# A change to a kernel

A Trainium2 kernel in raw Bass. Each change is traced through the code before it is run; then its result is given, and at the end why.

## The inputs

From the reference program:

~~~python
kernel_name = 'mk_decoder_preln_d1_seqx_r4_25f238'
~~~

The reference program's inputs, by name, type and shape:

~~~text
x: float32 [16, 128, 512]
ctx_2048: float32 [16, 128, 512]
mask_BxS2_bk0: bool [16, 128]
L0_attn_Wq: float32 [512, 512]
L0_attn_bq: float32 [512]
L0_attn_Wk: float32 [512, 512]
L0_attn_bk: float32 [512]
L0_attn_Wv: float32 [512, 512]
L0_attn_bv: float32 [512]
L0_attn_Wo: float32 [512, 512]
L0_attn_bo: float32 [512]
L0_attn_alibi_slopes: float32 [16]
L0_ffn_gate_w: float32 [512, 1536]
L0_ffn_up_w: float32 [512, 1536]
L0_ffn_down_w: float32 [1536, 512]
L0_ffn_gate_scale: float32 [1536]
L0_ffn_up_scale: float32 [1536]
L0_ffn_down_scale: float32 [512]
~~~

## The kernel

This version passes the check below. Parts that the changes do not touch are left out, as marked.

~~~python
from contextlib import ExitStack
import concourse.bass as bass
from concourse import mybir
B, S, D, H, F = 16, 128, 512, 16, 1536
HD = D // H
P = 128
KT = D // P
GT = 4
G = B // GT
TG = GT * S
HG = H // 4
FT = F // P
EPS = 1e-5
CAP = 30.0
X_SCALE = float(D) ** -0.5
NEG = 1e30
UNBOUNDED = 3e38
EXPONENT_BITS = 0x7F800000
MIN_NORMAL = 2.0 ** -6
ROUNDER = 1.5 * 2.0 ** 20
TO_NAN = 3.4028234663852886e38 / 464.0
ALU = mybir.AluOpType
ACT = mybir.ActivationFunctionType
AX = mybir.AxisListType
# ... lines 25 to 45 left out
def before_slot(g, k):
    if is_now(g, G - 1) and k // 2 + 1 == HG:
        return []
    return [("QK"[k % 2], k // 2 + 1)]
def after_slot(k):
    return [("N", i) for i in range(GT)] if k == 2 * HG - 3 else []
def is_now(g, n):
    return isinstance(g, int) and g == n
def slot_items(g, k):
    if is_now(g, 0):
        return []
    return [(n, k - lag) for n, lag in (("RO", 4), ("PT", 3), ("XS", 2), ("T2", 1)) if 0 <= k - lag < GT]
FIRST_USES = len(attention_order(0))
LOOP_USES = len(attention_order(1))
NPB = 4
NSB = 2
BEFORE_WO = 2
NORM_AT = 9
LAST_USES = len(attention_order(G - 1))
assert LOOP_USES % NPB == 0 and 2 * FT % 8 == 0 and 2 * FT % (8 - NPB) == 0
Q_BUFS = 3
SLABS = 3 * HG
HEAD_SLABS = SLABS // 3
SLABS_AT = [range(HEAD_SLABS + k, HEAD_SLABS + k + 1) if k < SLABS - HEAD_SLABS else () for k in range(2 * HG)]
def build(nc, x, memT, mem, mask, wT, bq, bk, bv, bo, slopes, gate_w, up_w, down_w, gate_s, up_s, down_s, out):
    quantized = nc.dram_tensor("quantized", [FT, 3, P, 512], F32).ap()
    with ExitStack() as ctx:
        def sb(name, shape, dt, where=ctx):
            return where.enter_context(nc.sbuf_tensor(name, shape, dt))
        def sem(name):
            return ctx.enter_context(nc.semaphore(name))
        bank = [ctx.enter_context(nc.psum_tensor(f"bank{n}", [P, 512], F32)) for n in range(8)]
# ... lines 78 to 85 left out
        minus_half = sb("minus_half", [P, GT], F32)
        gate_c = sb("gate_c", [P, FT], F32)
        up_c = sb("up_c", [P, FT], F32)
        half_gate = sb("half_gate", [P, FT], F32)
        fuse_c = sb("fuse_c", [P, FT], F32)
        R_WO, R_XT, R_CT, R_END = 12288, 16384, 20480, 24576
        reduced = sb("reduced", [P, R_END], F32R)
# ... lines 93 to 99 left out
        cT_lo = reduced[:, R_CT + 2048:R_END].rearrange("p (k n) -> p k n", k=KT)
        gu_w = reduced[:, 0:12288].rearrange("p (f w k n) -> p f w k n", f=FT, w=2, k=KT)
        down_q = reduced[:, R_WO:R_WO + 6144].rearrange("p (f n) -> p f n", f=FT)
        FD = (R_XT - R_WO) // 512
        x3 = [(xT_hi, xT_lo)] + [(cT_hi, cT_lo)] * (G - 1)
        att = ExitStack()
        with att:
# ... lines 107 to 110 left out
            alibi = sb("alibi", [P, H, S], F32, att)
            q_w = sb("q_w", [P, Q_BUFS, 512], F32, att)
            q_m = sb("q_m", [P, 2, 512], F32, att)
            q_z = sb("q_z", [P, 512], F32, att)
# ... lines 115 to 135 left out
        with ffn:
            tanh_g = sb("tanh_g", [P, 2, TG], F32, ffn)
            silu2 = sb("silu2", [P, 2, TG], F32, ffn)
            fused = sb("fused", [P, 2, TG], F32, ffn)
            f_parts = sb("f_parts", [P, FT, 2, TG], F32R, ffn)
            f_hi, f_lo = f_parts[:, :, 0], f_parts[:, :, 1]
            y_sb = sb("y_sb", [P, 2, D], F32, ffn)
            down_c = sb("down_c", [P, D], F32, ffn)
        EARLY = 4 * (4 * TG + TG + GT * D + 4 * GT * S + H * S + 512 * (Q_BUFS + 3) + TG + 2 * D)
        LATE_SLICE = (EARLY - 3 * 2 * 4 * TG) // (2 * 4 * TG)
# ... lines 146 to 154 left out
        bn_done, var_ready, eps_added, rstd_ready, xn_ready = (
            sem("bn_done"), sem("var_ready"), sem("eps_added"), sem("rstd_ready"), sem("xn_ready"))
        proj_filled = [sem(f"proj_filled{n}") for n in range(NPB)]
        proj_drained = [sem(f"proj_drained{n}") for n in range(NPB)]
        xT_hi_ready, v_ready, k_ready, q_ready = (
# ... lines 160 to 168 left out
        xs_step, xs_ready, xs_exped, xs_weight, x2_added = (
            sem("xs_step"), sem("xs_ready"), sem("xs_exped"), sem("xs_weight"), sem("x2_added"))
        q_loaded = [sem(f"q_loaded{n}") for n in range(Q_BUFS)]
        q_stored = [sem(f"q_stored{n}") for n in range(Q_BUFS)]
        q_step, q_prepared, q_rounded, q_pool = sem("q_step"), sem("q_prepared"), sem("q_rounded"), sem("q_pool")
        gu_loaded = [sem(f"gu_loaded{n}") for n in range(FT)]
        down_loaded, down_late_loaded, down_c_loaded = sem("down_loaded"), sem("down_late_loaded"), sem("down_c_loaded")
        filled = [sem(f"filled{n}") for n in range(8)]
# ... lines 177 to 180 left out
        y_stored = [sem(f"y_stored{n}") for n in range(2)]
        def proj_use(item, g):
            if isinstance(g, int):
                n = uses_start(g) + attention_order(g).index(item)
                return n % NPB, n // NPB
            n = FIRST_USES + attention_order(1).index(item)
            return n % NPB, n // NPB + (g - 1) * (LOOP_USES // NPB)
        def uses_start(g):
            if g == 0:
                return 0
            return FIRST_USES + (min(g, G - 1) - 1) * LOOP_USES + (LAST_USES if g >= G else 0)
        def uses_before(b_, g):
            return (FIRST_USES + NPB - 1 - b_) // NPB + (g - 1) * (LOOP_USES // NPB)
        PROJ_END = 2 * (uses_start(G) + len(attention_order(G))) // NPB
        def epilogue_slot(f, slot):
            if 1 <= f - 3 < 2 * HG:
                slot(f - 3)
        def ffn_use(item, g):
            name, n = item
# ... lines 200 to 203 left out
                b_, u = n, 4 * (g - 1)
            elif name == "D":
                b_, u = GT + n, 4 * g
            else:
                at = 2 * n + "GU".index(name)
                b_, u = at % 8, 1 + 4 * (g - 1) + at // 8
            return b_, u + (0 if b_ < NPB else 2 * FT // (8 - NPB))
        def t3_use(g, i):
            return ffn_use(("T3", i), g)
        def gu_use(item, g):
            return ffn_use(item, g)
        def token_tile(g, i):
            if isinstance(g, int):
                return x_res[:, g * GT + i, :]
            return x_res[:, bass.ds(g * GT + i, 1), :].rearrange("p a n -> p (a n)")
        def next_group_tile(g, i):
            return token_tile(0 if is_now(g, G - 1) else g + 1, i)
        def wait_apart(e, semaphore, value):
            e.wait_ge(semaphore, value)
            if not isinstance(value, int):
                e.nop(nofuse=True)
        def wait_proj(e, item, g):
            b, n = proj_use(item, g)
            e.wait_ge(proj_filled[b], n + 1)
            return proj_bank[b]
        def proj_sem(item, g):
            return proj_drained[proj_use(item, g)[0]]
        block = ctx.enter_context(nc.Block())
        @block.sync
        def _(sp):
            x_t = x.rearrange("b s d -> s b d")
            for i in range(GT):
                sp.dma_start(x_res[:, i, :], x_t[:, i, :]).then_inc(x_first_loaded[i], 16)
            for m in (2, 0, 1, 3):
                sp.dma_start(raw[m].rearrange("p (k n) -> p k n", k=KT),
                             wT[m].rearrange("(k p) n -> p k n", p=P)).then_inc(raw_loaded[m], 16)
            for dst, src in ((bq_c[:], bq), (bk_c[:], bk), (gate_c[:], gate_s), (up_c[:], up_s),
                             (slope_b[:], slopes.partition_broadcast(P)), (bv_b[:], bv.partition_broadcast(P)),
                             (bo_b[:], bo.partition_broadcast(P)),
                             (mask_u8[:].rearrange("p b s -> p (b s)"), mask.partition_broadcast(P))):
                sp.dma_start(dst, src).then_inc(params_loaded, 16)
            sp.wait_ge(w_lo_made, 3)
            sp.dma_start(x_res[:, GT:B, :], x_t[:, GT:B, :]).then_inc(x_rest_loaded, 16)
            def quantize_slab(g, hg, c):
                n = 3 * hg + c
                f = (g - 1) * HG + hg
                src = (gate_w, up_w)[c].rearrange("(k p) (f m) -> f p k m", p=P, m=P) if c < 2 else \
                    down_w.rearrange("(f p) n -> f p n", p=P)
                dst = q_w[:, n % Q_BUFS, :]
                if n >= Q_BUFS:
                    wait_apart(sp, q_stored[n % Q_BUFS], 16 * (n // Q_BUFS) + (g - 1) * (16 * SLABS // Q_BUFS))
                if c < 2:
                    dst = dst.rearrange("p (k m) -> p k m", k=KT)
                    sp.dma_start(dst, src[bass.ds(f, 1)].rearrange("a p k m -> p (a k) m"))\
                        .then_inc(q_loaded[n % Q_BUFS], 16)
                else:
                    sp.dma_start(dst, src[bass.ds(f, 1)].rearrange("a p n -> p (a n)"))\
                        .then_inc(q_loaded[n % Q_BUFS], 16)
            def store_slab(g, hg, c):
                n = 3 * hg + c
                f = (g - 1) * HG + hg
                wait_apart(sp, q_rounded, n + 1 + (g - 1) * 12)
                sp.dma_start(quantized[bass.ds(f, 1), c].rearrange("a p n -> p (a n)"), q_w[:, n % Q_BUFS, :])\
                    .then_inc(q_stored[n % Q_BUFS], 16)
            def load_memT(g, i):
                b = (g - 1) * GT + i
                n = i % 2
                if i >= 2:
                    bk_, u = proj_use(("XS", i - 2), g)
                    wait_apart(sp, proj_filled[bk_], u + 1)
                sp.dma_start(memT_sb[:, n], memT[bass.ds(b, 1)].rearrange("a (k p) m -> p (a k) m", p=P))\
                    .then_inc(memT_loaded[n], 16)
            def load_mem(g, i):
                b = (g - 1) * GT + i
                n = i % 2
                if i >= 2:
                    bk_, u = proj_use(("RO", i - 2), g)
                    wait_apart(sp, proj_filled[bk_], u + 1)
                sp.dma_start(mem_sb[:, n], mem[bass.ds(b, 1)].rearrange("a m d -> m (a d)"))\
                    .then_inc(mem_loaded[n], 16)
            def iteration(g):
                between = {Q_BUFS - 1: [(load_memT, 0), (load_mem, 0), (load_memT, 1), (load_mem, 1)],
                           8: [(load_memT, 2)], 9: [(load_memT, 3)], 10: [(load_mem, 2)], 11: [(load_mem, 3)]}
                slabs = [(hg, c) for hg in range(HG) for c in range(3)]
                for n, (hg, c) in enumerate(slabs):
                    if n >= Q_BUFS:
                        store_slab(g, *slabs[n - Q_BUFS])
                    quantize_slab(g, hg, c)
                    for load, i in between.get(n, []):
                        load(g, i)
                for slab in slabs[-Q_BUFS:]:
                    store_slab(g, *slab)
                for i in (2, 3):
                    bk_, u = proj_use(("RO", i), g)
                    wait_apart(sp, proj_filled[bk_], u + 1)
                for n in range(Q_BUFS):
                    wait_apart(sp, q_stored[n], g * (16 * SLABS // Q_BUFS))
            with sp.Fori(1, G - 1) as g:
                iteration(g)
            iteration(G - 1)
            for i in range(2):
                load_memT(G, i)
                load_mem(G, i)
            b_, u = proj_use(("K", HG - 1), G - 1)
            sp.wait_ge(proj_filled[b_], u + 1)
            between = {7: [(load_memT, 2), (load_memT, 3)], 10: [(load_mem, 2), (load_mem, 3)]}
            for f in range(FT):
                for load, i in between.get(f, []):
                    load(G, i)
                sp.dma_start(gu_w[:, f].rearrange("p w k n -> p w (k n)").bitcast(F32),
                             quantized[f, 0:2].rearrange("w p n -> p w n")).then_inc(gu_loaded[f], 16)
            b_, u = proj_use(("WO", GT - 1), G)
            sp.wait_ge(proj_filled[b_], u + 1)
            sp.dma_start(down_q[:, 0:FD].bitcast(F32), quantized[0:FD, 2].rearrange("f p n -> p f n"))\
                .then_inc(down_loaded, 16)
            b_, u = gu_use(("U", FT - 1), 0)
            sp.wait_ge(filled[b_], u + 1)
            sp.dma_start(down_q[:, FD:].bitcast(F32), quantized[FD:, 2].rearrange("f p n -> p f n"))\
                .then_inc(down_late_loaded, 16)
            for i in (2, 3):
                b_, u = proj_use(("RO", i), G)
                sp.wait_ge(proj_drained[b_], 2 * (u + 1))
            sp.dma_start(down_c[:], down_s.partition_broadcast(P)).then_inc(down_c_loaded, 16)
            def store_out(g):
                for i in range(GT):
                    wait_apart(sp, y_ready, i + 1 + g * GT)
                    sp.dma_start(out[bass.ds(g * GT + i, 1)].rearrange("a s d -> s (a d)"), y_sb[:, i % 2, :])\
                        .then_inc(y_stored[i % 2], 16)
            with sp.Fori(0, G) as g:
                store_out(g)
            sp.wait_ge(y_stored[0], 16 * B // 2)
            sp.wait_ge(y_stored[1], 16 * B // 2)
        @block.gpsimd
        def _(pool):
            pool.memset(identity[:], 0.0).then_inc(consts_made, 1)
            pool.memset(ones[:], 1.0).then_inc(consts_made, 1)
            pool.memset(minus_half[:], -0.5).then_inc(consts_made, 1)
            pool.iota(rel[:], pattern=[[-1, S]], base=0, channel_multiplier=1,
                      allow_small_or_imprecise_dtypes=True).then_inc(rel_made, 1)
            pool.memset(qbd[:], 0.0).then_inc(qbd_zeroed, 1)
            pool.wait_ge(consts_made, 3)
            pool.affine_select(out=identity[:], in_=identity[:], compare_op=ALU.not_equal, fill=1.0,
                               base=0, pattern=[[-1, P]], channel_multiplier=1).then_inc(identity_made, 1)
            def norm_scale(n):
                wait_apart(pool, var_ready, n * GT + GT)
                pool.tensor_scalar(var_eps[:], mv[:, :, 1], EPS, 1.0, ALU.add, ALU.mult).then_inc(eps_added, 1)
                pool.wait_ge(eps_added, n + 1)
                pool.tensor_tensor(rstd[:], var_eps[:], minus_half[:], ALU.pow).then_inc(rstd_ready, 1)
            def low_part(g, hg):
                m = g * HG + hg
                pool.wait_ge(ctx_hi, m + 1)
                pool.tensor_tensor(cT_lo[:, hg, :], ctxT[:], cT_hi[:, hg, :].bitcast(F32), ALU.subtract)\
                    .then_inc(ctx_lo, 1)
            def causal(g, hg):
                for i in range(GT):
                    wait_apart(pool, exped, (g * HG + hg) * GT + i + 1)
                    pool.affine_select(out=probs[:, i], in_=probs[:, i], compare_op=ALU.is_ge, fill=0.0,
                                       base=0, pattern=[[0, 4], [1, S]], channel_multiplier=-1).then_inc(masked, 1)
            def round_slab(g, n):
                w, m = q_w[:, n % Q_BUFS, :], q_m[:, n % 2, :]
                at = (g - 1) * SLABS + n
                pool.wait_ge(q_prepared, 2 * at + 2)
                pool.tensor_tensor(w, w, m, ALU.add).then_inc(q_pool, 1)
                pool.wait_ge(q_pool, at + 1)
                pool.tensor_tensor(w, w, m, ALU.subtract).then_inc(q_rounded, 1)
            def rounds(g, slabs):
                if not is_now(g, 0):
                    for n in slabs:
                        round_slab(g, n)
            def add_bo(g, tiles=range(GT)):
                for i in tiles:
                    wait_apart(pool, xn_ready, (GT if is_now(g, 0) else 2 * g * GT))
                    pool.tensor_tensor(token_tile(g, i), token_tile(g, i), bo_b[:], ALU.add).then_inc(bo_added, 1)
            def heads(g):
                for hg in range(HG):
                    if is_now(g, 0) and hg == 1:
                        add_bo(0)
                    causal(g, hg)
                    if hg > 0:
                        low_part(g, hg - 1)
                    rounds(g, SLABS_AT[2 * hg])
                    rounds(g, SLABS_AT[2 * hg + 1])
                    if hg == 1:
                        norm_scale(2 * g + 1)
            norm_scale(0)
            pool.wait_ge(params_loaded, 16 * 8)
            heads(0)
            def iteration(g):
                low_part(g - 1, HG - 1)
                rounds(g, (0, 1))
                add_bo(g)
                rounds(g, (2, 3))
                norm_scale(2 * g)
                heads(g)
            with pool.Fori(1, G - 1) as g:
                iteration(g)
            iteration(G - 1)
            low_part(G - 1, HG - 1)
            def ffn_lows(g):
                for f in range(FT):
                    if is_now(g, 0) and f == BEFORE_WO:
                        norm_scale(2 * G)
                    if is_now(g, 0) and f == NORM_AT:
                        norm_scale(2 * G + 1)
                    pool.wait_ge(f_hi_ready, g * FT + f + 1)
                    pool.tensor_tensor(f_lo[:, f, :], fused[:, f % 2, :], f_hi[:, f, :].bitcast(F32),
                                       ALU.subtract).then_inc(f_lo_ready, 1)
            ffn_lows(0)
            with pool.Fori(1, G - 1) as g:
                norm_scale(g + 2 * G + 1)
                ffn_lows(g)
            ffn_lows(G - 1)
        @block.scalar
        def _(act):
            def weight_high(m):
                act.wait_ge(raw_loaded[m], 16)
                dst = w_hi[:, m] if m < 3 else wo_hi
                act.activation(dst.rearrange("p k n -> p (k n)"), raw[m], ACT.Copy).then_inc(w_hi_made, 1)
            def x_high(name, i, g):
                src = wait_proj(act, (name, i), g)
                act.activation(xT_hi[:, :, i * S:(i + 1) * S], src[:].rearrange("p (k s) -> p k s", k=KT),
                               ACT.Copy).then_inc(xT_hi_ready, 1)
            def k_out(g, hg):
                src = wait_proj(act, ("K", hg), g)
                act.activation(kT[:], src[:], ACT.Identity, bias=bk_c[:, hg % HG:hg % HG + 1])\
                    .then_inc(proj_sem(("K", hg), g), 2)
            def q_out(g, hg):
                src = wait_proj(act, ("Q", hg), g)
                if is_now(g, 0) and hg == 0:
                    act.wait_ge(qbd_zeroed, 1)
                    act.wait_ge(params_loaded, 16 * 8)
                for j in range(4):
                    rows = slice(HD * j, HD * (j + 1))
                    ins = act.activation(qbd[rows, j, :], src[rows, :], ACT.Identity, bias=bq_c[rows, hg % HG:hg % HG + 1])
                ins.then_inc(proj_sem(("Q", hg), g), 2)
            def softmax_terms(g, hg):
                def tanh(i):
                    act.wait_ge(biased, (g * HG + hg) * GT + i + 1)
                    act.activation(probs[:, i], probs[:, i], ACT.Tanh, scale=1.0 / (float(HD) ** 0.5 * CAP))\
                        .then_inc(tanhed, 1)
                def exp(i):
                    act.wait_ge(tanhed, (g * HG + hg) * GT + i + 1)
                    act.activation(probs[:, i], probs[:, i], ACT.Exp, scale=CAP).then_inc(exped, 1)
                tanh(0)
                for i in range(1, GT):
                    tanh(i)
                    exp(i - 1)
                exp(GT - 1)
            def context_high(g, hg):
                act.wait_ge(ctx_normed, g * HG + hg + 1)
                act.activation(cT_hi[:, hg, :], ctxT[:], ACT.Copy).then_inc(ctx_hi, 1)
            def slot(g, k):
                for name, i in slot_items(g, k):
                    n = i % 2
                    at = (g - 1) * GT + i
                    if name == "PT":
                        src = wait_proj(act, ("PT", i), g)
                        act.activation(x_pT[:, n, :], src[:, 0:S], ACT.Copy).then_inc(proj_sem(("PT", i), g), 2)
                    if name == "XS":
                        act.wait_ge(xs_ready, at + 1)
                        act.activation(x_sc[:, n, :], x_sc[:, n, :], ACT.Exp, bias=x_bias[:, n:n + 1],
                                       accum_out=x_den[:, n:n + 1]).then_inc(xs_exped, 1)
                    if name == "T2":
                        src = wait_proj(act, ("T2", i), g)
                        act.activation(x2T[:].rearrange("p k s -> p (k s)"), src[:], ACT.Copy)\
                            .then_inc(proj_sem(("T2", i), g), 2)
            def heads(g):
                for hg in range(HG):
                    softmax_terms(g, hg)
                    for k in (2 * hg, 2 * hg + 1):
                        for name, i in before_slot(g, k):
                            (q_out if name == "Q" else k_out)(g, i)
                        if k % 2 == 0 and hg > 0:
                            context_high(g, hg - 1)
                        slot(g, k)
                        for name, i in after_slot(k):
                            x_high(name, i, g)
            weight_high(2)
            for i in range(GT):
                x_high("T1", i, 0)
            for m in (0, 1, 3):
                weight_high(m)
            q_out(0, 0)
            k_out(0, 0)
            heads(0)
            with act.Fori(1, G - 1) as g:
                context_high(g - 1, HG - 1)
                heads(g)
            context_high(G - 2, HG - 1)
            heads(G - 1)
            context_high(G - 1, HG - 1)
            def x3_high(g):
                for i in range(GT):
                    bk_, u = t3_use(g, i)
                    act.wait_ge(filled[bk_], u + 1)
                    act.activation(cT_hi[:, :, i * S:(i + 1) * S], bank[bk_][:].rearrange("p (k s) -> p k s", k=KT),
                                   ACT.Copy).then_inc(x3_hi_ready, 1)
            def high(g, f):
                bk_, u = gu_use(("U", f), g)
                act.wait_ge(drained[bk_], 2 * (u + 1))
                if is_now(g, 0) and f == LATE_SLICE:
                    for b_ in range(NPB):
                        act.wait_ge(proj_drained[b_], PROJ_END)
                act.activation(f_hi[:, f, :], fused[:, f % 2, :], ACT.Copy).then_inc(f_hi_ready, 1)
            def gates(g):
                for f in range(FT):
                    bk_, u = gu_use(("G", f), g)
                    act.wait_ge(filled[bk_], u + 1)
                    act.activation(tanh_g[:, f % 2, :], bank[bk_][:], ACT.Tanh, scale=half_gate[:, f:f + 1])\
                        .then_inc(tanh_ready, 1)
                    if f >= 1:
                        high(g, f - 1)
                    if is_now(g, 0):
                        epilogue_slot(f, lambda k: slot(G, k))
                high(g, FT - 1)
            act.wait_ge(fuse_c_made, 3)
            gates(0)
            x3_high(1)
            with act.Fori(1, G - 1) as g:
                gates(g)
                x3_high(g + 1)
            gates(G - 1)
        @block.vector
        def _(dve):
            def norm_stats(n, i, tile):
                dve.bn_stats(bn[:, i, :], tile).then_inc(bn_done, 1)
            def norm_moments(n):
                for i in range(GT):
                    wait_apart(dve, bn_done, n * GT + i + 1)
                    dve.bn_aggr(mv[:, i, :], bn[:, i, :]).then_inc(var_ready, 1)
            def norm_apply(n, tile):
                dve.wait_ge(rstd_ready, n + 1)
                for i in range(GT):
                    dve.tensor_scalar(xn[:, i, :], tile(i), mv[:, i, 0:1], rstd[:, i:i + 1], ALU.subtract,
                                      ALU.mult).then_inc(xn_ready, 1)
            def norm(n, tile):
                for i in range(GT):
                    norm_stats(n, i, tile(i))
                norm_moments(n)
                norm_apply(n, tile)
            def x_low(name, i, g):
                b_, u = proj_use((name, i), g)
                dve.wait_ge(xT_hi_ready, GT * (g + (name == "N")) + i + 1)
                dve.tensor_tensor(xT_lo[:, :, i * S:(i + 1) * S], proj_bank[b_][:].rearrange("p (k s) -> p k s", k=KT),
                                  xT_hi[:, :, i * S:(i + 1) * S].bitcast(F32), ALU.subtract)\
                    .then_inc(proj_drained[b_], 2)
            def v_out(g, tiles=range(GT)):
                for i in tiles:
                    src = wait_proj(dve, ("V", i), g)
                    dve.tensor_tensor(v[:, i, :], src[:], bv_b[:], ALU.add).then_inc(proj_sem(("V", i), g), 2)
            def wo_out(g, tiles=range(GT)):
                for i in tiles:
                    src = wait_proj(dve, ("WO", i), g)
                    t = token_tile(g - 1, i)
                    dve.wait_ge(bo_added, (g - 1) * GT + i + 1)
                    dve.tensor_tensor(t, src[:], t, ALU.add).then_inc(proj_sem(("WO", i), g), 2)
                    b_, u = proj_use(("WO", i), g)
                    wait_apart(dve, proj_drained[b_], 2 * (u + 1))
                    if i < GT - 1 or is_now(g, G):
                        norm_stats(2 * g, i, t)
            def alibi_add(g, hg):
                m = g * HG + hg
                for i in range(GT):
                    dve.wait_ge(scores_filled, m * GT + i + 1)
                    dve.tensor_tensor(probs[:, i].rearrange("p j s -> p (j s)"), score_bank[i % NSB][:],
                                      alibi[:, 4 * hg:4 * hg + 4].rearrange("p j s -> p (j s)"), ALU.add)\
                        .then_inc(biased, 1)
            def normalize_context(g, hg):
                m = g * HG + hg
                dve.wait_ge(ctx_filled, m + 1)
                if not (is_now(g, 0) and hg == 0):
                    dve.wait_ge(ctx_lo, m)
                dve.reciprocal(ctxT[:], den_bank[:]).then_inc(recip_done, 1)
                dve.wait_ge(recip_done, m + 1)
                dve.tensor_tensor(ctxT[:], ctx_bank[:], ctxT[:], ALU.mult).then_inc(ctx_normed, 1)
            def masks(g):
                at = g - 1
                dve.tensor_copy(mask_cap[:], mask_u8[:, bass.ds(at * GT, GT), :]).then_inc(mask_step, 1)
                dve.wait_ge(mask_step, 1 + at)
                dve.tensor_reduce(valid[:], mask_cap[:], AX.X, ALU.max).then_inc(mask_ready, 1)
                wait_apart(dve, mask_ready, 2 * at + 1)
                dve.tensor_scalar(mask_cap[:], mask_cap[:], UNBOUNDED, -NEG, ALU.mult, ALU.add).then_inc(mask_ready, 1)
            def slot(g, k):
                for name, i in slot_items(g, k):
                    n = i % 2
                    at = (g - 1) * GT + i
                    if name == "XS":
                        src = wait_proj(dve, ("XS", i), g)
                        dve.wait_ge(mask_ready, 2 * g)
                        dve.scalar_tensor_tensor(x_sc[:, n, :], src[:, 0:S], X_SCALE, mask_cap[:, i, :], ALU.mult,
                                                 ALU.min).then_inc(proj_sem(("XS", i), g), 2)
                        b_, u = proj_use(("XS", i), g)
                        dve.wait_ge(proj_drained[b_], 2 * (u + 1))
                        dve.tensor_reduce(x_bias[:, n:n + 1], x_sc[:, n, :], AX.X, ALU.max, negate=True)\
                            .then_inc(xs_ready, 1)
                    if name == "RO":
                        dve.wait_ge(xs_exped, at + 1)
                        dve.reciprocal(x_rec[:, n:n + 1], x_den[:, n:n + 1]).then_inc(xs_weight, 1)
                        dve.wait_ge(xs_weight, 2 * at + 1)
                        dve.tensor_tensor(x_w[:, n:n + 1], x_rec[:, n:n + 1], valid[:, i:i + 1], ALU.mult)\
                            .then_inc(xs_weight, 1)
                        dve.wait_ge(xs_weight, 2 * at + 2)
                        src = wait_proj(dve, ("RO", i), g)
                        t = token_tile(g - 1, i)
                        dve.scalar_tensor_tensor(t, src[:], x_w[:, n:n + 1], t, ALU.mult, ALU.add)\
                            .then_inc(proj_sem(("RO", i), g), 2)
            def prepare_slab(g, n):
                at = (g - 1) * SLABS + n
                w, m, z = q_w[:, n % Q_BUFS, :], q_m[:, n % 2, :], q_z[:]
                dve.wait_ge(q_loaded[n % Q_BUFS], 16 * (n // Q_BUFS + 1) + (g - 1) * (16 * SLABS // Q_BUFS))
                if n > 0:
                    dve.wait_ge(q_prepared, 2 * at)
# ... lines 616 to 622 left out
                dve.tensor_tensor(w, w, z, ALU.add).then_inc(q_prepared, 1)
            def prepares(g, slabs):
                if not is_now(g, 0):
                    for n in slabs:
                        prepare_slab(g, n)
            def heads(g):
                def next_tile(i):
                    return next_group_tile(g, i)
                for hg in range(HG):
                    alibi_add(g, hg)
                    if hg > 0:
                        normalize_context(g, hg - 1)
                    elif not is_now(g, 0):
                        norm_stats(2 * g, GT - 1, token_tile(g - 1, GT - 1))
                        norm_moments(2 * g)
                        norm_apply(2 * g, lambda i: token_tile(g - 1, i))
                    for k in (2 * hg, 2 * hg + 1):
                        slot(g, k)
                        prepares(g, SLABS_AT[k])
                        if k == 3:
# ... lines 643 to 647 left out
                        if k == GT:
                            if not is_now(g, 0):
                                wait_proj(dve, ("T2", GT - 1), g)
                            norm_apply(2 * g + 1, next_tile)
# ... lines 652 to 658 left out
            def weight_low(n, m):
                dve.wait_ge(w_hi_made, n + 1)
                hi, lo = (w_hi[:, m], w_lo[:, m]) if m < 3 else (wo_hi, wo_lo)
                dve.tensor_tensor(lo.rearrange("p k n -> p (k n)"), raw[m],
                                  hi.rearrange("p k n -> p (k n)").bitcast(F32), ALU.subtract)\
                    .then_inc(w_lo_made, 1)
# ... lines 665 to 683 left out
            def iteration(g):
                normalize_context(g - 1, HG - 1)
                v_out(g, (0, 1))
                prepares(g, (0,))
                v_out(g, (2,))
                prepares(g, (1,))
                v_out(g, (3,))
                prepares(g, (2,))
                masks(g)
                wo_out(g, (0, 1))
                prepares(g, (3,))
                wo_out(g, (2, 3))
                heads(g)
# ... lines 697 to 701 left out
            def x3_low(g):
                for i in range(GT):
                    bk_, u = t3_use(g, i)
                    dve.wait_ge(x3_hi_ready, (g - 1) * GT + i + 1)
                    dve.tensor_tensor(cT_lo[:, :, i * S:(i + 1) * S], bank[bk_][:].rearrange("p (k s) -> p k s", k=KT),
                                      cT_hi[:, :, i * S:(i + 1) * S].bitcast(F32), ALU.subtract)\
                        .then_inc(drained[bk_], 2)
            def fuse(g, slices=range(FT)):
                for f in slices:
                    at = g * FT + f
                    bg, ug = gu_use(("G", f), g)
                    bu, uu = gu_use(("U", f), g)
# ... lines 714 to 722 left out
                    if is_now(g, 0):
                        if f == BEFORE_WO:
                            norm_apply(2 * G, lambda i: token_tile(G - 1, i))
                        epilogue_slot(f, lambda k: slot(G, k))
                        if f == NORM_AT - 1:
                            for i in range(GT):
# ... lines 729 to 733 left out
            def y_out(g):
                dve.wait_ge(down_c_loaded, 16)
                for i in range(GT):
# ... lines 737 to 739 left out
                    if i >= 2:
                        dve.wait_ge(y_stored[i % 2], 16 * (i // 2) + g * 32)
                    elif not is_now(g, 0):
                        dve.wait_ge(y_stored[i % 2], g * 32)
                    dve.tensor_tensor(y_sb[:, i % 2, :], bank[bk_][:], down_c[:], ALU.mult).then_inc(drained[bk_], 2)
# ... lines 745 to 749 left out
            norm_moments(2 * G)
            fuse(0, range(BEFORE_WO, FT))
            x3_low(1)
            y_out(0)
# ... lines 754 to 761 left out
        def _(pe):
            def take(item, g):
                b_, u = proj_use(item, g)
                if not (is_now(g, 0) and u == 0):
                    pe.wait_ge(proj_drained[b_], 2 * u)
                return proj_bank[b_], proj_filled[b_]
            def transposes(dst, n, i):
                pe.wait_ge(xn_ready, n * GT + i + 1)
                for k in range(KT):
                    ins = pe.transpose(dst[:, k * S:(k + 1) * S], xn[:, i, k * P:(k + 1) * P], identity[:])
                return ins
            def t1(name, i, g, n):
                dst, done = take((name, i), g)
                transposes(dst, n, i).then_inc(done, 1)
            def products(dst, pairs):
                for n, (stationary, moving) in enumerate(pairs):
                    ins = pe.matmul(dst, stationary, moving, start=(n == 0), stop=(n == len(pairs) - 1))
                return ins
            def v_proj(g):
                if is_now(g, 0):
                    for b_ in range(NPB):
                        pe.wait_ge(proj_drained[b_], 2 * GT // NPB)
                for i in range(GT):
                    dst, done = take(("V", i), g)
                    t = slice(i * S, (i + 1) * S)
                    products(dst[:], [p for k in range(KT) for p in (
                        (xT_hi[:, k, t], w_hi[:, 2, k]), (xT_hi[:, k, t], w_lo[:, 2, k]),
                        (xT_lo[:, k, t], w_hi[:, 2, k]))]).then_inc(done, 1)
            def wo_proj(g):
                pe.wait_ge(ctx_lo, g * HG)
                for i in range(GT):
                    dst, done = take(("WO", i), g)
                    t = slice(i * S, (i + 1) * S)
                    products(dst[:], [p for k in range(KT) for p in (
                        (cT_hi[:, k, t], wo_hi[:, k]), (cT_hi[:, k, t], wo_lo[:, k]),
                        (cT_lo[:, k, t], wo_hi[:, k]))]).then_inc(done, 1)
            def qk_proj(g, name, hg):
                m = "QK".index(name)
                dst, done = take((name, hg), g)
                n = slice(hg % HG * P, (hg % HG + 1) * P)
                products(dst[:], [p for k in range(KT) for p in (
                    (w_hi[:, m, k, n], xT_hi[:, k]), (w_hi[:, m, k, n], xT_lo[:, k]),
                    (w_lo[:, m, k, n], xT_hi[:, k]))]).then_inc(done, 1)
            def scores(g, hg):
                m = g * HG + hg
                if hg == 0 and not is_now(g, 0):
                    for b_ in range(NPB):
                        pe.wait_ge(proj_drained[b_], 2 * uses_before(b_, g))
                else:
                    for name in ("Q", "K"):
                        b_, u = proj_use((name, hg), g)
                        pe.wait_ge(proj_drained[b_], 2 * (u + 1))
                for i in range(GT):
                    t = slice(i * S, (i + 1) * S)
                    if not (is_now(g, 0) and hg == 0 and i < NSB):
                        pe.wait_ge(biased, m * GT - NSB + i + 1)
                    pe.matmul(score_bank[i % NSB][:], kT[:, t], qbd[:, :, t], start=True, stop=True)\
                        .then_inc(scores_filled, 1)
            def context(g, hg):
                m = g * HG + hg
                if not (is_now(g, 0) and hg == 0):
                    pe.wait_ge(ctx_normed, m)
                if hg == 0:
                    b_, u = proj_use(("V", GT - 1), g)
                    pe.wait_ge(proj_drained[b_], 2 * (u + 1))
                    b_, u = proj_use(("V", GT - 2), g)
                    pe.wait_ge(proj_drained[b_], 2 * (u + 1))
                for i in range(GT):
# ... lines 830 to 838 left out
                ins.then_inc(ctx_filled, 1)
            def slot(g, k):
                for name, i in slot_items(g, k):
                    n = i % 2
                    dst, done = take((name, i), g)
                    if name == "T2":
                        transposes(dst, 2 * g, i).then_inc(done, 1)
                    if name == "XS":
                        b_, u = proj_use(("T2", i), g)
                        pe.wait_ge(proj_drained[b_], 2 * (u + 1))
                        pe.wait_ge(memT_loaded[n], 16 * (i // 2 + 1) + (g - 1) * 32)
                        products(dst[:, 0:S], [(x2T[:, k_, :], memT_sb[:, n, k_, :]) for k_ in range(KT)])\
                            .then_inc(done, 1)
                    if name == "PT":
                        pe.wait_ge(xs_exped, (g - 1) * GT + i + 1)
                        pe.transpose(dst[:, 0:S], x_sc[:, n, :], identity[:]).then_inc(done, 1)
                    if name == "RO":
                        b_, u = proj_use(("PT", i), g)
                        pe.wait_ge(proj_drained[b_], 2 * (u + 1))
                        pe.wait_ge(mem_loaded[n], 16 * (i // 2 + 1) + (g - 1) * 32)
                        pe.matmul(dst[:], x_pT[:, n, :], mem_sb[:, n, :], start=True, stop=True).then_inc(done, 1)
            def heads(g):
                for hg in range(HG):
                    scores(g, hg)
                    for k in (2 * hg, 2 * hg + 1):
                        for name, i in before_slot(g, k):
                            if i == HG and name == "Q":
                                for n in range(GT):
                                    b_, u = proj_use(("N", n), g)
                                    pe.wait_ge(proj_drained[b_], 2 * (u + 1))
                            qk_proj(g, name, i)
                        slot(g, k)
                        for name, i in after_slot(k):
                            t1(name, i, g, 2 * g + 1)
# ... lines 873 to 889 left out
            def ffn_take(bk_, u):
                if not (isinstance(u, int) and u == 0):
                    pe.wait_ge(drained[bk_], 2 * u)
                return bank[bk_]
            def t3(g):
                for i in range(GT):
                    bk_, u = t3_use(g, i)
                    dst = ffn_take(bk_, u)
                    transposes(dst, g + 2 * G, i).then_inc(filled[bk_], 1)
            def gate_up(g, slices=range(FT)):
                for i in range(GT if not is_now(g, 0) else 0):
                    bk_, u = t3_use(g, i)
                    pe.wait_ge(drained[bk_], 2 * (u + 1))
                if is_now(g, 0):
                    for i in range(GT):
                        b_, u = proj_use(("N", i), G - 1)
                        pe.wait_ge(proj_drained[b_], 2 * (u + 1))
                for f in slices:
                    pe.wait_ge(gu_loaded[f], 16)
                    if is_now(g, 0) and f == 0:
                        pe.wait_ge(biased, G * HG * GT)
                    if is_now(g, 0) and f == 1:
                        pe.wait_ge(ctx_normed, G * HG)
                    for w, name in ((0, "G"), (1, "U")):
                        bk_, u = gu_use((name, f), g)
                        dst = ffn_take(bk_, u)
                        products(dst[:], [(gu_w[:, f, w, k], part[:, k]) for k in range(KT) for part in x3[g if is_now(g, 0) else 1]])\
                            .then_inc(filled[bk_], 1)
                    if is_now(g, 0):
                        epilogue_slot(f, lambda k: slot(G, k))
            def down(g):
                for i in range(GT):
                    bk_, u = gu_use(("D", i), g)
                    dst = ffn_take(bk_, u)
                    t = slice(i * S, (i + 1) * S)
                    for f in range(FT):
                        if i == 0:
                            pe.wait_ge(f_lo_ready, g * FT + f + 1)
                        if is_now(g, 0) and i == 0 and f in (0, FD):
                            pe.wait_ge(down_loaded if f == 0 else down_late_loaded, 16)
                        for n, part in enumerate((f_hi, f_lo)):
                            ins = pe.matmul(dst[:], part[:, f, t], down_q[:, f], start=(f + n == 0),
                                            stop=(f + n == FT))
                    ins.then_inc(filled[bk_], 1)
            gate_up(0, range(BEFORE_WO))
            wo_proj(G)
            gate_up(0, range(BEFORE_WO, FT))
            for b_ in range(NPB):
                pe.wait_ge(proj_drained[b_], PROJ_END)
# ... lines 939 to 946 left out
def kernel(**inputs):
# ... lines 948 to 951 left out
    def per_partition(vector):
        return np.ascontiguousarray(vector.reshape(-1, P).T)
# ... lines 954 to 967 left out
    args = [nc.dram_tensor(k, v.shape, mybir.dt.from_np(v.dtype), kind="ExternalInput").ap()
            for k, v in arrays.items()]
    out = nc.dram_tensor("out", (B, S, D), F32, kind="ExternalOutput").ap()
# ... lines 971 to 974 left out
~~~

## The check

Each version is built for the chip and then run in the instruction-level simulator with its race detector on. The run must end, and the outputs must be finite and agree with the reference within bounds. A version can fail by a data race, a semaphore race, a deadlock, NaN or inf, wrong values, a read of memory that it has not written, or a refusal by the build. The simulator fills memory that was never written with NaN and refuses most reads of bytes that still belong to an earlier tile.

## Change 1, to the kernel above

~~~diff
--- before.py
+++ after.py
@@ -281,37 +281,51 @@
                     wait_apart(sp, proj_filled[bk_], u + 1)
                 sp.dma_start(mem_sb[:, n], mem[bass.ds(b, 1)].rearrange("a m d -> m (a d)"))\
                     .then_inc(mem_loaded[n], 16)
+            def load_gate_up(f):
+                sp.dma_start(gu_w[:, f].rearrange("p w k n -> p w (k n)").bitcast(F32),
+                             quantized[f, 0:2].rearrange("w p n -> p w n")).then_inc(gu_loaded[f], 16)
+            slabs = [(hg, c) for hg in range(HG) for c in range(3)]
             def iteration(g):
-                between = {Q_BUFS - 1: [(load_memT, 0), (load_mem, 0), (load_memT, 1), (load_mem, 1)],
+                between = {Q_BUFS: [(load_memT, 0), (load_mem, 0), (load_memT, 1), (load_mem, 1)],
                            8: [(load_memT, 2)], 9: [(load_memT, 3)], 10: [(load_mem, 2)], 11: [(load_mem, 3)]}
-                slabs = [(hg, c) for hg in range(HG) for c in range(3)]
-                for n, (hg, c) in enumerate(slabs):
-                    if n >= Q_BUFS:
-                        store_slab(g, *slabs[n - Q_BUFS])
-                    quantize_slab(g, hg, c)
-                    for load, i in between.get(n, []):
+                for n in range(Q_BUFS, SLABS):
+                    for load, i in between.get(n, []) if n == Q_BUFS else []:
                         load(g, i)
-                for slab in slabs[-Q_BUFS:]:
+                    store_slab(g, *slabs[n - Q_BUFS])
+                    quantize_slab(g, *slabs[n])
+                    for load, i in between.get(n, []) if n > Q_BUFS else []:
+                        load(g, i)
+                if is_now(g, G - 1):
+                    b_, u = proj_use(("K", HG - 1), g)
+                    sp.wait_ge(proj_filled[b_], u + 1)
+                for n, slab in enumerate(slabs[-Q_BUFS:]):
+                    if is_now(g, G - 1):
+                        for f in range(FT - HG)[3 * n:3 * n + 3]:
+                            load_gate_up(f)
                     store_slab(g, *slab)
+                for n in range(Q_BUFS):
+                    wait_apart(sp, q_stored[n], g * (16 * SLABS // Q_BUFS))
+                    if not is_now(g, G - 1):
+                        quantize_slab(g + 1, *slabs[n])
                 for i in (2, 3):
                     bk_, u = proj_use(("RO", i), g)
                     wait_apart(sp, proj_filled[bk_], u + 1)
-                for n in range(Q_BUFS):
-                    wait_apart(sp, q_stored[n], g * (16 * SLABS // Q_BUFS))
+            for slab in slabs[:Q_BUFS]:
+                quantize_slab(1, *slab)
             with sp.Fori(1, G - 1) as g:
                 iteration(g)
             iteration(G - 1)
             for i in range(2):
                 load_memT(G, i)
                 load_mem(G, i)
-            b_, u = proj_use(("K", HG - 1), G - 1)
-            sp.wait_ge(proj_filled[b_], u + 1)
-            between = {7: [(load_memT, 2), (load_memT, 3)], 10: [(load_mem, 2), (load_mem, 3)]}
-            for f in range(FT):
-                for load, i in between.get(f, []):
-                    load(G, i)
-                sp.dma_start(gu_w[:, f].rearrange("p w k n -> p w (k n)").bitcast(F32),
-                             quantized[f, 0:2].rearrange("w p n -> p w n")).then_inc(gu_loaded[f], 16)
+            load_gate_up(FT - 4)
+            load_gate_up(FT - 3)
+            load_memT(G, 2)
+            load_memT(G, 3)
+            load_gate_up(FT - 2)
+            load_gate_up(FT - 1)
+            load_mem(G, 2)
+            load_mem(G, 3)
             b_, u = proj_use(("WO", GT - 1), G)
             sp.wait_ge(proj_filled[b_], u + 1)
             sp.dma_start(down_q[:, 0:FD].bitcast(F32), quantized[0:FD, 2].rearrange("f p n -> p f n"))\
@@ -473,9 +487,9 @@
                     for k in (2 * hg, 2 * hg + 1):
                         for name, i in before_slot(g, k):
                             (q_out if name == "Q" else k_out)(g, i)
+                        slot(g, k)
                         if k % 2 == 0 and hg > 0:
                             context_high(g, hg - 1)
-                        slot(g, k)
                         for name, i in after_slot(k):
                             x_high(name, i, g)
             weight_high(2)
~~~

### Trace

1. Hunks in order.
 - SP gains `load_gate_up(f)`: `quantized` to `gu_w[:, f]`, `gu_loaded[f]`. `slabs` moves out of `iteration`.
 - SP `iteration`: slabs 0..2 are no longer loaded at its head. They are loaded for g=1 before the loop and for g+1 at the end of iteration g, touching `q_w` and `q_loaded`. The first mem loads are keyed at n=3.
 - SP `iteration(G - 1)`: a wait on K(3) goes in front of the last three stores, and gate/up loads 0..7 are split among them: 0..2, 3..5 and 6..7, one batch in front of each store. The RO waits move behind the `q_stored` waits.
 - SP epilogue: loads 8..11 are interleaved with memT and mem 2, 3 in a new order.
 - ACT `heads`: `slot(g, k)` moves ahead of `context_high(g, hg - 1)`.

2. Constants: G=4, GT=4, HG=4, FT=12, SLABS=12, Q_BUFS=3, HEAD_SLABS=4, so `SLABS_AT[k]` is slab 4+k for k=0..7. The loop `sp.Fori(1, G - 1)` has g=1, 2; g=3 is traced with an integer.

3. Does the prefetch overwrite a slab still in use? Slabs 9, 10, 11 sit in buffers 0, 1, 2. For each n, `wait_apart(sp, q_stored[n], g * (16 * SLABS // Q_BUFS))` waits for 64g, four stores per buffer per group, and only then does `quantize_slab(g + 1, *slabs[n])` write buffer n. At g=1 buffer 0 receives stores of slabs 0, 3, 6, 9, giving 64. The store follows `q_rounded`, which follows `q_prepared`, so DVE and Pool have finished with the buffer too. The Trainium skill's DMA page says a full increment means the data has landed, so that wait closes it.

4. Could `q_loaded` satisfy the wrong wait? DVE wants `16 * (n // Q_BUFS + 1) + (g - 1) * 64`: slab 9 of g=1 wants 64, slab 0 of g=2 wants 80. The increment from 64 to 80 is issued after slab 9 was stored, hence after its wait was met. One load per buffer is in flight at a time, and values climb 16, 32, 48, 64, 80.

5. Indices of the prefetch. Inside `quantize_slab`, f = (g+1-1)*4 + 0: g=1 gives 4, g=2 gives 8, inside 12 rows. With g=3, `if not is_now(g, G - 1)` suppresses it, and a runtime g makes `is_now` false, so both loop trips do prefetch. The inner n is 0..2, so its `q_stored` branch is skipped, which the wait just before replaces. For g=1 the three loads stand right before the loop, the same queue position as before.

6. Store/load order in the body. For n=3..11: store slab n-3, load slab n. At n=3 the four mem loads precede store 0, where they previously followed load 2; the sequence on SP is unchanged. At n=8, 9, 10, 11 the mem loads still follow the slab load. The list `slabs[-3:]` covers 9, 10, 11, so all twelve are stored once.

7. Are `memT_sb` and `mem_sb` protected across iterations? `load_memT(g, 0)` and the other three have no inner wait; their guard was the RO(2), RO(3) wait at the end of the preceding iteration. It still stands, only after the prefetch. RO(3) filled means XS(3) is done as well, since PE completes matmuls in order. The prefetch touches only `q_w`, so it does not need the guard.

8. Are `w_hi` and `w_lo` dead when `gu_w` is loaded early? `gu_w` is `reduced[:, 0:12288]`; `R_WO` starts at 12288, so wo, xT and cT are untouched. For g=3, `before_slot` returns nothing at k=6, 7; Q(3) and K(3) run at k=4 and 5, and V earlier. The moved wait `proj_filled[b_], u + 1` for K(3) is the same wait that guarded all these loads before. PE ends its matmuls in program order, so K(3) filled covers Q, K and V reads. The exact layout of the weights is in left-out lines, but the old version used the same K(3) guard.

9. Are rows 0..7 of `quantized` landed? Stores use f=(g-1)*4+hg: g=1 writes 0..3, g=2 writes 4..7. SP waited for `q_stored` 64 and then 128 on all three buffers before entering g=3. `range(8)[0:3]`, `[3:6]`, `[6:9]` give 0..2, 3..5, 6..7. Rows 8..11 are loaded after the g=3 waits for 192. Each f is loaded once with its own `gu_loaded[f]`.

10. Can the K(3) wait in front of stores 9..11 block PE from K(3)? PE reaches K(3) at k=5 after slots up to 4. XS(2) at k=4 needs memT 2, issued at n=8, after store 5; slab 5 is `SLABS_AT[1]`. Further, SP has already passed `load_mem(g, 3)`, which waits for RO(1) at k=5, later on PE than K(3). Thus K(3) is already filled by then, and no earlier work needs slabs 9..11 stored.

11. Epilogue order on SP: gu 8, 9; memT 2, 3; gu 10, 11; mem 2, 3. `epilogue_slot` runs k=f-3. memT 2 waits XS(0) at k=2, f=5; memT 3 waits XS(1) at f=6; both need only gu up to 6. XS(2) at f=7 takes memT 2, XS(3) at f=8 takes memT 3. mem 2 waits RO(0) at f=7, mem 3 waits RO(1) at f=8; RO(2) at f=9 and RO(3) at f=10 consume them. gu 10 and 11 are issued before those RO waits, so no cycle arises.

12. ACT reorder: does slot(g, 2hg) need anything from `context_high(g, hg - 1)`? The slot waits PT filled, `xs_ready`, T2 filled. DVE runs `normalize_context(g, hg - 1)` before its slot; that needs `ctx_lo` ≥ g*4+hg-1, whose last increment comes from context_high(hg-2), done by ACT in the previous head group. So DVE reaches its slot. PE's PT needs `xs_exped` from ACT slot k-1, and its XS needs T2 drained from ACT slot k-1; RO needs PT drained from k-1. All precede on ACT.

13. The Pool side of that reorder: `low_part(g, hg - 1)` now comes later and delays rounds 4+2hg, 5+2hg. At k=4, slot needs memT 2, slab 5, Pool hg=0. At k=6, RO(2) needs mem 2, which follows store 7, Pool hg=1. At k=2 only the first mem loads matter. RO(3) at k=7 needs mem 3 after store 8, Pool hg=2, whose low_part(1) needs ACT context_high(1) after slot(4), long past. `norm_scale(2g+1)` ends Pool hg=1 and feeds DVE `norm_apply` at k=4, after DVE's slot(4). No loop closes. Parts of DVE `heads`, `prepare_slab` and PE `heads` are left out; the printed waits show no reverse edge.

14. Data of the reorder: slot touches `x_pT`, `x_sc`, `x2T`; context_high reads `ctxT` and writes `cT_hi`. They are disjoint, and `ctxT` is kept until DVE's `ctx_lo` wait, so a later read is safe. For g=0 slots are empty.

15. Weighing: no fault found. The riskiest new access is the early write of `gu_w` over the attention weights in `iteration(G - 1)`, closed by the K(HG-1) `proj_filled` wait directly before it; next is the `q_w` prefetch, closed by the `q_stored` wait at 64g. The remaining risk is in left-out bank orders. The forecast is a pass.

Verdict before the run: it passes the check (chance of passing: 90 in 100).

### Result

The version passed the check.

## Why change 1 passed

A near version deadlocked:

~~~text
DeadlockException: Deadlock detected!
simulate(): machine quiescent with 21 timeline(s) still parked — deadlock:
  core 0 I-1540: parked on SemWait { wait: SyncWait { sync_type: semaphore, id: 189, ant_name: Some("filled6"), wait_mode: sem_ge_imm, wait_value: Some(2), wait_reg: None }, receive_overhead_ns: 8 }
  core 0 I-2801: parked on SemWait { wait: SyncWait { sync_type: semaphore, id: 200, ant_name: Some("tanh_ready"), wait_mode: sem_ge_imm, wait_value: Some(4), wait_reg: None }, receive_overhead_ns: 11 }
[cut]
~~~

From that version to this one:

~~~diff
--- before.py
+++ after.py
@@ -299,8 +299,8 @@
                     b_, u = proj_use(("K", HG - 1), g)
                     sp.wait_ge(proj_filled[b_], u + 1)
-                done = iter(range(FT - HG) if is_now(g, G - 1) else ())
                 for n, slab in enumerate(slabs[-Q_BUFS:]):
-                    for f in (done if n == Q_BUFS - 1 else [f for f, _ in zip(done, range(3))]):
-                        load_gate_up(f)
+                    if is_now(g, G - 1):
+                        for f in range(FT - HG)[3 * n:3 * n + 3]:
+                            load_gate_up(f)
                     store_slab(g, *slab)
                 for n in range(Q_BUFS):
~~~

The easiest place to break was the count of early gate/up loads. PE runs `pe.wait_ge(gu_loaded[f], 16)` for every f in 0..11, and each `gu_loaded[f]` is raised only by its own `load_gate_up(f)`. In the passing version `range(FT - HG)[3 * n:3 * n + 3]` gives 0..2, 3..5 and 6..7, and the tail adds 8..11: twelve loads, one each.

The near version drew from a shared iterator with `zip(done, range(3))`. By Python's rule, `zip` takes from `done` before it finds `range(3)` exhausted. The first pass keeps 0, 1, 2 and discards 3, the second keeps 4, 5, 6 and discards 7, and nothing is left for the last pass. `gu_loaded[3]` stays at 0.

The message fits: `tanh_ready` is awaited at 4, the tanh of f=3, and `filled6` at 2, likely that slice's gate product on bank 6. The bank formula for g=0 is partly left out, and the cut message does not show PE's own wait.

The K(3) `proj_filled` wait still guards the overwritten attention weights, and the `q_stored` wait at 64g guards the prefetch. Both are read from the code; only the run as a whole confirms them.

On a chip. No chip run of this version is shown, and a pass in the simulator leaves that open.

The trace in hindsight. The forecast was right. Step 9 decided it: its slices 0..2, 3..5, 6..7, with 8..11 after, supply every `gu_loaded[f]`, exactly what the near version missed.

Step 12 is false where it says of `ctx_lo` "whose last increment comes from context_high(hg-2)": ACT's `context_high` raises `ctx_hi`, and Pool's `low_part` for hg-2 raises `ctx_lo`. For hg of 2 or 3 that Pool work follows `causal` of hg-1, whose `exped` increments ACT issues in the preceding head group. For hg=1 it is `low_part(g - 1, HG - 1)` at the head of Pool's iteration, fed by the `context_high(g - 1, HG - 1)` that ACT issues before `heads(g)`. So the conclusion stands.

Steps 8 and 13 rested partly on left-out lines: the weight layout, and parts of `heads` and `prepare_slab`. The pass settles those doubts for the simulated run only.

To carry over. When per-slice loads are split into batches across a loop, list the indices each batch really issues and match them to every per-slice wait. A shared iterator placed first in `zip` with a shorter range loses one item per batch.
